# A change to a kernel

A Trainium2 kernel in raw Bass. Each change is traced through the code before it is run; then its result is given, and at the end why.

## The inputs

From the reference program:

~~~python
kernel_name = 'mk_decoder_preln_d1_seqx_r4_0e5453'
~~~

The reference program's inputs, by name, type and shape:

~~~text
x: float32 [8, 512, 256]
ctx_1024: float32 [8, 512, 256]
L0_attn_W_A: float32 [16, 256]
L0_attn_W_V: float32 [256, 256]
L0_attn_W_O: float32 [256, 256]
L0_attn_b_O: float32 [256]
L0_xattn_WK: float32 [256, 256]
L0_xattn_WV: float32 [256, 256]
L0_xattn_WQ: float32 [256, 256]
L0_ffn_router_w: float32 [256, 16]
L0_ffn_wg_r: float32 [16, 256, 64]
L0_ffn_wu_r: float32 [16, 256, 64]
L0_ffn_wd_r: float32 [16, 64, 256]
L0_ffn_wg_s: float32 [2, 256, 128]
L0_ffn_wu_s: float32 [2, 256, 128]
L0_ffn_wd_s: float32 [2, 128, 256]
~~~

## The kernel

This version passes the check below. Parts that the changes do not touch are left out, as marked.

~~~python
from contextlib import ExitStack
import concourse.bass as bass
from concourse import mybir
P = 128
ALU = mybir.AluOpType
ACT = mybir.ActivationFunctionType
AX = mybir.AxisListType
F32 = mybir.dt.float32
F16 = mybir.dt.float16
BF16 = mybir.dt.bfloat16
U32 = mybir.dt.uint32
I32 = mybir.dt.int32
B, S, E = 8, 512, 256
H, D = 16, 16
NE, MR = 16, 64
C = S // P
K2 = E // P
NSH = 2
PAIRS = NE * MR // P
MID = NSH + PAIRS
# ... lines 21 to 24 left out
SLOTS = 3
X_H = 256.0
X_W = 64.0
# ... lines 28 to 34 left out
X_MID = 16.0
TURNED = ["mix.0", "mix.1", "combT", "h2.0", "h2.1", "pt0", "pt1", "p0", "pt2", "p1", "pt3", "p2", "p3", "h3.0", "h3.1",
          "h1.0", "h1.1", "none"]
SCORE = ["z", "g0", "g1", "g2", "s0", "s1", "g3", "s2", "g4", "s3", "g5", "g6", "g7", "g8", "g9", "none"]
ROWS = ["logit", "v0", "v2", "u0", "o0", "o2", "u1", "u2", "u3", "u4", "u5", "u6", "u7", "u8", "u9", "none"]
AHEAD = 3
# ... lines 41 to 46 stand in the diff
        self.sem, self.per_round, self.before = sem, per_round, before
    def at(self, n, count):
        return n * self.per_round + (count + self.before)
class Banks:
    def __init__(self, order, banks, ready, taken):
        assert len(order) % 2 == 0
        self.order, self.banks = order, banks
        self.reached = {}
        n = len(order)
        self.ready, self.taken = Signal(ready, n, n), Signal(taken, n, n)
    def bank(self, use):
        return self.banks[self.order.index(use) % 2]
# ... lines 59 to 62 left out
    def is_taken(self, it, use):
        return self.taken.at(it, self.order.index(use) + 1)
    def is_free(self, it, use):
        return self.taken.at(it, self.order.index(use) - 1)
    def reach(self, eng, signal, it, use=None):
        key = (id(eng), signal is self.ready)
        at = self.reached.get(key, 0)
        to = len(self.order) if use is None else self.order.index(use)
        if to > at:
            eng.wait_ge(signal.sem, signal.at(it, at))
            eng.sem_inc(signal.sem, to - at)
        self.reached[key] = 0 if use is None else to + 1
# ... lines 75 to 77 left out
    def take(self, dve, it, use):
        self.reach(dve, self.taken, it, use)
# ... lines 80 to 86 left out
def decoder_layer(nc, x, xr, ctxT, wa, wv, wo, bo, wq, wk, wvx, rw, gu_s, wd_s, gu_r, wd_r, out):
    with ExitStack() as ctx:
        def sb(name, shape, dt=F32):
            return ctx.enter_context(nc.sbuf_tensor(name, shape, dt))
        def bank(name, shape=(P, 512), dt=F32):
            return ctx.enter_context(nc.psum_tensor(name, list(shape), dt))
        def sem(name):
            return ctx.enter_context(nc.semaphore(name))
        def sig(name, per_batch, before=0):
            return Signal(sem(name), per_batch, before)
# ... lines 97 to 105 left out
        w_d = sb("w_d", [P, 2, MID, E], F16)
# ... lines 107 to 126 left out
        toep = sb("toep", [P, 2, H, S], F16)
# ... lines 128 to 146 left out
        x_out = sb("x_out", [P, C, E])
# ... lines 148 to 152 left out
        l_shift = sb("l_shift", [P, C, NE])
        l_exp = sb("l_exp", [P, C, NE])
        e2_in = sb("e2_in", [P, C])
        e2 = sb("e2", [P, C])
# ... lines 157 to 164 left out
        combT = sb("combT", [NE, S])
        gated = sb("gated", [P, SLOTS, S])
        mid = sb("mid", [P, 2, SLOTS, S], F16)
# ... lines 168 to 192 left out
        staged, at = {}, 0
# ... lines 194 to 199 left out
                at += k * n
            staged[name] = flat.rearrange("p (k n) -> p k n", k=k)
        comb_rows = stage[:, 0:PAIRS * S].rearrange("p (q s) -> p q s", q=PAIRS)
# ... lines 203 to 208 stand in the diff
                  probT[:].rearrange("p a n (k e) -> p a (n k) e", e=E))]
        for n in range(3):
            q_v = [stage[:, 1024 * (2 * n + i):1024 * (2 * n + i + 1)].bitcast(F16) for i in range(2)]
# ... lines 212 to 214 left out
        turned = Banks(TURNED, [bank(f"turned{k}") for k in range(2)], sem("turned_ready"), sem("turned_taken"))
        score = Banks(SCORE, [bank(f"score{k}") for k in range(2)], sem("score_ready"), sem("score_taken"))
        rows = Banks(ROWS, [bank(f"rows{k}") for k in range(2)], sem("rows_ready"), sem("rows_taken"))
        wide = bank("wide", [P, 2, 512])
        comb_dram = nc.dram_tensor("comb_scratch", [NE, S], F32, kind="Internal").ap()
# ... lines 220 to 231 left out
        held = {eng.engine: sem(f"held_{n}") for n, eng in (("dve", nc.vector), ("pool", nc.gpsimd), ("sp", nc.sync))}
        x_loaded = sig("x_loaded", 16)
        xb_loaded = sig("xb_loaded", 16)
        c_loaded = [sem(f"c_loaded{n}") for n in range(B)]
        ctx_stored = [sem(f"ctx_stored{n}") for n in range(B)]
# ... lines 237 to 239 left out
        y_stored = sig("y_stored", 16, 16)
# ... lines 241 to 274 left out
        x_kept = sig("x_kept", 1, 1)
# ... lines 276 to 278 left out
        shifted = sig("shifted", 2)
        l_exped = sig("l_exped", 2)
        weighed = sig("weighed", 8)
        comb_stored = sig("comb_stored", 16)
        comb_loaded = [sig(f"comb_loaded{n}", 32) for n in range(2)]
        tanh_done = sig("tanh_done", MID)
        opened = sig("opened", PAIRS)
# ... lines 286 to 292 stand in the diff
            eng.sem_inc(held[eng.engine], 1)
        def backwards(row):
# ... lines 295 to 301 stand in the diff
                iteration(1, True, True, False, True)
            for it, c in CONTEXT_IN.items():
                iteration(it, True, True, True, True, c)
            with eng.Fori(2 + len(CONTEXT_IN), B - 1) as it:
# ... lines 306 to 312 stand in the diff
            return (pairs[n][1][:, half, 2 * (u - K2):2 * (u - K2) + 2].rearrange("p c e -> p (c e)"), X_VX / X_W)
        block = ctx.enter_context(nc.Block())
        @block.sync
        def _(sp):
            def load_x(b, turned_in=None):
                if turned_in is not None:
                    sp.wait_ge(turned.ready.sem, turned.is_ready(turned_in, "h1.1"))
                elif not isinstance(b, int) or b > 0:
                    sp.wait_ge(h1p_split.sem, h1p_split.at(b - 4, 1))
                sp.dma_start(x_in[:], xr[b].rearrange("(c p) e -> p c e", p=P)).then_inc(x_loaded.sem, 16)
            def load_residual(b):
                if not isinstance(b, int) or b > 0:
                    sp.wait_ge(rows.taken.sem, rows.is_taken(b, "o2"))
                sp.dma_start(x_bo[:], x[b].rearrange("(c p) e -> p c e", p=P)).then_inc(xb_loaded.sem, 16)
# ... lines 327 to 331 left out
            def move_h1(b):
                sp.wait_ge(rows.ready.sem, rows.is_ready(b - 1, "v2"))
# ... lines 334 to 336 left out
            def load_context(n):
                if n >= 2:
                    sp.wait_ge(c_split.sem, c_split.at(n - 2 if n < B - 1 else n - 1, K2))
                sp.dma_start(cT_ins[n], ctxT[n].rearrange("(k p) s -> p k s", p=P)).then_inc(c_loaded[n], 16)
            def store_context(n):
                sp.wait_ge(ctx_taken.sem, ctx_taken.at(n, UNITS))
                for dram, buf, inner in ((q_dram, pairs[n][0], "p a k s -> p (a k s)"),
                                         (v_dram, pairs[n][1], "p a c e -> p (a c e)")):
                    sp.dma_start(dram[n], buf.rearrange(inner)).then_inc(ctx_stored[n], 16)
            def fetch_context(it, b):
                if isinstance(b, int):
                    sp.wait_ge(ctx_stored[b], 32)
# ... lines 349 to 354 stand in the diff
                if name == "wk":
                    load_context(0)
                    sp.dma_start(b_o[:], bo.partition_broadcast(P)).then_inc(bo_loaded, 16)
                if name == "wo":
                    sp.wait_ge(const_made, 1)
                    sp.dma_start(z_dram.rearrange("b r s -> (b r) s")[:, 0:PAD].rearrange("(n p) s -> p n s", p=P),
# ... lines 361 to 363 left out
            def iteration(it, f, m, d, n, c=None):
                if m and d:
                    move_mix(it - 1)
                if f:
                    sp.wait_ge(z_split.sem, z_split.at(it, 1))
# ... lines 369 to 383 stand in the diff
                    load_residual(it)
                if f and m and not d:
                    load_context(4)
                    load_context(5)
                if f:
                    sp.wait_ge(z_stored.sem, z_stored.at(it, 16))
                    if not m:
                        sp.wait_ge(pads_stored, 16)
                    if m:
                        sp.wait_ge(mix_ready.sem, mix_ready.at(it - 1, 2))
                    for a in range(2):
                        src = z_dram[it, a * H:(a + 1) * H, PAD - P + 1:ZROW]
                        skewed = bass.AP(src.tensor, src.offset, [[1, P], [ZROW, H], [1, S]])
                        sp.dma_start(toep[:, a], skewed).then_inc(toep_loaded.sem, 16)
# ... lines 398 to 411 left out
                if c is not None:
                    store_context(c)
                    if c + 1 < B:
# ... lines 415 to 419 left out
                if d:
                    sp.wait_ge(y_taken.sem, y_taken.at(it - 2, 2))
                    sp.dma_start(out[it - 2].rearrange("(c p) e -> p c e", p=P), x_out[:]).then_inc(y_stored.sem, 16)
# ... lines 423 to 430 stand in the diff
            pool.memset(ident[:], 0.0).then_inc(const_made, 1)
            pool.memset(future[:], 0.0).then_inc(const_made, 1)
# ... lines 433 to 442 left out
            pool.sem_inc(x_kept.sem, 1)
            pool.sem_inc(mid_split.sem, MID)
            def reciprocal_deviation(b, n):
                hold(pool, aggr_done[n], aggr_done[n].at(b, 1))
                pool.tensor_scalar(var_eps[n][:], mean_var[n][:, :, 1], EPS, X_H ** -2, ALU.add,
# ... lines 448 to 457 stand in the diff
                for c in range(C):
                    last = pool.tensor_tensor(x_bo[:, c], x_bo[:, c], b_o[:], ALU.add)
# ... lines 460 to 465 left out
            def iteration(it, f, m, d, n, c=None):
                first = f and m and not d
                if f and not m:
                    part_context_columns(0)
                if m:
                    add_bias(it - 1)
                if c is not None:
                    part_context_columns(c)
                if d:
                    part_mid(it - 2, 0)
                if first:
                    part_context_columns(2)
                    part_context_columns(3)
                if m:
                    reciprocal_deviation(it - 1, 1)
                for j in range(MID):
                    if d and j:
                        part_mid(it - 2, j)
                    if f and not m and j == 2:
                        part_context_columns(1)
                    if first and j in (0, 2):
                        part_context_columns(4 + j // 2)
                    if n and j == (4 if d else 5 if m else 1):
                        reciprocal_deviation(it + 1, 0)
# ... lines 490 to 496 stand in the diff
            def part_weights(some):
                for i in some:
# ... lines 499 to 501 left out
                    act.activation(dst[:, 0, k, at], staged[name][:, k, at], ACT.Copy, scale=X_W).then_inc(w_hi, 1)
            def part_product():
                for k in range(K2):
                    act.wait_ge(qk_product, k + 1)
                    act.activation(w_qk[:, 0, k], wide[:, k, 0:E], ACT.Copy,
                                   scale=X_QK / (X_W * X_W * 16)).then_inc(qk_hi, 1)
            def part_turned(it, b, dst, hi, use):
                for k in range(K2):
                    act.wait_ge(turned.ready.sem, turned.is_ready(it, f"{use}.{k}"))
                    act.activation(dst[:, 0, k], turned.bank(f"{use}.{k}")[:], ACT.Copy).then_inc(hi.sem, 1)
            def part_h1(b):
# ... lines 513 to 515 left out
                act.activation(h1p[:, 0].rearrange("p k c e -> p c k e"), x_in[:].rearrange("p c (k e) -> p c k e", k=K2),
                               ACT.Copy).then_inc(h1p_hi.sem, 1)
# ... lines 518 to 525 left out
            def part_values(it, b, c):
                act.wait_ge(rows.ready.sem, rows.is_ready(it, f"v{c}"))
                act.activation(val[:, 0, c:c + 2].rearrange("p c e -> p (c e)"), rows.bank(f"v{c}")[:], ACT.Copy,
                               scale=X_V / (X_H * X_W)).then_inc(val_hi.sem, 1)
            def part_context_columns(n):
# ... lines 531 to 533 left out
                for k in range(K2):
                    act.activation(cTs[n % 2][:, 0, k], cT_ins[n][:, k], ACT.Copy).then_inc(c_hi.sem, 1)
            def part_context(n, units):
                if n in SAME_PAIR and 0 in units:
                    act.wait_ge(ctx_stored[SAME_PAIR[n]], 32)
                for u in units:
                    act.wait_ge(ctx_ready.sem, ctx_ready.at(n, u + 1))
                    dst, scale = context_unit(n, u, 0)
                    act.activation(dst, wide[:, u % 2], ACT.Copy, scale=scale).then_inc(ctx_hi.sem, 1)
            def exp_scores(it, b, c):
                act.wait_ge(score_maxed.sem, score_maxed.at(b, c + 1))
                n = P * (c + 1)
                act.activation(prob[:, c % 2, 0:n], score.bank(f"s{c}")[:, 0:n], ACT.Exp, bias=s_bias[:, c:c + 1],
                               scale=1 / (X_Q * X_H), accum_out=s_sum[:, c:c + 1]).then_inc(prob_ready.sem, 1)
            def part_prob(it, b, c):
                act.wait_ge(turned.ready.sem, turned.is_ready(it, f"pt{c}"))
# ... lines 550 to 563 stand in the diff
                act.wait_ge(score.taken.sem, score.is_taken(b, "z"))
                act.activation(z_parts[:, 0], z_exp[:], ACT.Copy, scale=z_rsum[:]).then_inc(z_hi.sem, 1)
            def keep_x(b):
                act.wait_ge(h_ready[2].sem, h_ready[2].at(b, 2))
                act.wait_ge(y_stored.sem, y_stored.at(b, 0))
                act.activation(x_out[:], x_res[:], ACT.Copy).then_inc(x_kept.sem, 1)
            def z_powers(b):
                act.wait_ge(z_maxed.sem, z_maxed.at(b, 2))
                act.activation(z_exp[:], backwards(score.bank("z")[0:H, :]), ACT.Exp, bias=z_bias[:],
                               scale=D ** -0.5 / (X_H * X_W), accum_out=z_sum[:]).then_inc(z_exped.sem, 1)
            def iteration(it, f, m, d, n, c=None):
# ... lines 575 to 577 left out
                    part_weights(range(10, 12))
                    part_context(1, (2, 3))
                    part_weights(range(12, len(pieces)))
# ... lines 581 to 589 stand in the diff
                for g in range(K2):
                    if first:
                        take_first_mix(g)
                    elif m:
# ... lines 594 to 651 left out
                if d:
                    part_mid(it - 2, MID - 1)
                if n and d:
                    z_powers(it + 1)
                elif n:
                    part_turned(it, it + 1, h1T, h1T_hi, "h1")
            part_weights(range(EARLY))
            part_turned(-1, 0, h1T, h1T_hi, "h1")
            part_product()
# ... lines 661 to 667 stand in the diff
            for banks in (score, rows):
                dve.sem_inc(banks.taken.sem, len(banks.order))
            for n in range(3):
                dve.sem_inc(h_ready[n].sem, 1)
            dve.sem_inc(y_taken.sem, 4)
            def part_weights(some):
                for i in some:
# ... lines 675 to 677 left out
                    dve.scalar_tensor_tensor(dst[:, 1, k, at], staged[name][:, k, at], X_W, dst[:, 0, k, at],
                                             ALU.mult, ALU.subtract).then_inc(w_lo, 1)
            def part_product():
                for k in range(K2):
                    dve.wait_ge(qk_hi, k + 1)
                    dve.scalar_tensor_tensor(w_qk[:, 1, k], wide[:, k, 0:E], X_QK / (X_W * X_W * 16), w_qk[:, 0, k],
                                             ALU.mult, ALU.subtract).then_inc(qk_lo, 1)
# ... lines 685 to 694 left out
            def normalise(b, it, n, src, dst):
                if n:
                    dve.wait_ge(turned.ready.sem, turned.was_ready(it, f"h{n + 1}.1"))
# ... lines 698 to 726 left out
            def part_values(it, b, c):
                rows.take(dve, it, f"v{c}")
                dve.wait_ge(val_hi.sem, val_hi.at(b, c // 2 + 1))
                dve.scalar_tensor_tensor(val[:, 1, c:c + 2].rearrange("p c e -> p (c e)"), rows.bank(f"v{c}")[:],
                                         X_V / (X_H * X_W), val[:, 0, c:c + 2].rearrange("p c e -> p (c e)"),
                                         ALU.mult, ALU.subtract).then_inc(rows.taken.sem, 1)
# ... lines 733 to 739 left out
            def score_max(it, b, c):
                score.take(dve, it, f"s{c}")
                dve.wait_ge(score.ready.sem, score.is_ready(it, f"s{c}"))
# ... lines 743 to 745 left out
                dve.tensor_scalar(s_bias[:, c:c + 1], s_nmax[:, c:c + 1], 1 / (X_Q * X_H), None,
                                  ALU.mult).then_inc(score_maxed.sem, 1)
            def score_sum(it, b, c):
                dve.wait_ge(prob_ready.sem, prob_ready.at(b, c + 1))
                dve.tensor_scalar(s_scaled[:, c:c + 1], s_sum[:, c:c + 1], X_P * X_VX, None,
                                  ALU.mult).then_inc(prob_scaled.sem, 1)
                dve.wait_ge(prob_scaled.sem, prob_scaled.at(b, c + 1))
                dve.reciprocal(s_rsum[:, c:c + 1], s_scaled[:, c:c + 1]).then_inc(score.taken.sem, 1)
            def part_prob(it, b, c):
                turned.take(dve, it, f"pt{c}")
                dve.wait_ge(probT_hi.sem, probT_hi.at(b, c + 1))
                n = P * (c + 1)
                dve.scalar_tensor_tensor(probT[:, 1, c % 2, 0:n], turned.bank(f"pt{c}")[:, 0:n], X_P,
                                         probT[:, 0, c % 2, 0:n], ALU.mult, ALU.subtract).then_inc(turned.taken.sem, 1)
            def attended(it, c):
                turned.take(dve, it, f"p{c}")
                dve.wait_ge(score.taken.sem, score.is_taken(it, f"s{c}"))
# ... lines 763 to 792 stand in the diff
                dve.tensor_scalar(logit[:], rows.bank("logit")[:, 0:C * NE].rearrange("p (c e) -> p c e", c=C),
                                  1 / (X_H * X_W), None, ALU.mult).then_inc(rows.taken.sem, 1)
                hold(dve, rows.taken, rows.is_taken(it, "logit"))
                for c in range(C):
                    last = dve.max(top[:, c], logit[:, c])
                last.then_inc(topped.sem, 1)
                hold(dve, topped, topped.at(b, 1))
                for c in range(C):
                    last = dve.max_index(top_i[:, c], top[:, c], logit[:, c])
                last.then_inc(top_found.sem, 1)
                dve.tensor_tensor(e2_in[:], top[:, :, 1], top[:, :, 0], ALU.subtract).then_inc(shifted.sem, 1)
                dve.tensor_tensor(l_shift[:], logit[:], top[:, :, 0:1].to_broadcast([P, C, NE]),
                                  ALU.subtract).then_inc(shifted.sem, 1)
                dve.wait_ge(top_found.sem, top_found.at(b, 1))
                dve.tensor_copy(top_f[:], top_i[:, :, 0:2]).then_inc(weighed.sem, 1)
            def z_invert(b):
                dve.wait_ge(z_exped.sem, z_exped.at(b, 1))
                dve.tensor_scalar(z_scaled[:], z_sum[:], 1 / X_Z, None, ALU.mult).then_inc(z_summed.sem, 1)
                dve.wait_ge(z_summed.sem, z_summed.at(b, 1))
                dve.reciprocal(z_rsum[:], z_scaled[:]).then_inc(score.taken.sem, 1)
# ... lines 813 to 816 left out
            def weigh(b):
                dve.wait_ge(l_exped.sem, l_exped.at(b, 2))
                dve.reduce_sum(l_sum[:], l_exp[:], AX.X).then_inc(weighed.sem, 1)
                dve.tensor_scalar(w_one[:], e2[:], 1.0, None, ALU.add).then_inc(weighed.sem, 1)
                dve.wait_ge(weighed.sem, weighed.at(b, 3))
                dve.scalar_tensor_tensor(w_den[:], l_sum[:], 1e-9, w_one[:], ALU.mult, ALU.add).then_inc(weighed.sem, 1)
                dve.wait_ge(weighed.sem, weighed.at(b, 4))
                dve.reciprocal(w_1[:], w_den[:]).then_inc(weighed.sem, 1)
                dve.wait_ge(weighed.sem, weighed.at(b, 5))
                dve.tensor_tensor(w_2[:], w_1[:], e2[:], ALU.mult).then_inc(weighed.sem, 1)
            def combine(b):
                dve.wait_ge(weighed.sem, weighed.at(b, 6))
                for c in range(C):
                    dve.tensor_scalar(comb1[:, c], expert_no[:], top_f[:, c, 0:1], w_1[:, c:c + 1],
                                      ALU.is_equal, ALU.mult)
                    last = dve.tensor_scalar(comb2[:, c], expert_no[:], top_f[:, c, 1:2], w_2[:, c:c + 1],
                                             ALU.is_equal, ALU.mult)
                last.then_inc(weighed.sem, 1)
                dve.wait_ge(weighed.sem, weighed.at(b, 7))
                dve.tensor_tensor(comb[:], comb1[:], comb2[:], ALU.add).then_inc(weighed.sem, 1)
            def take_comb(it):
                turned.take(dve, it, "combT")
                dve.wait_ge(turned.ready.sem, turned.is_ready(it, "combT"))
                dve.tensor_copy(combT[:], turned.bank("combT")[0:NE, :]).then_inc(turned.taken.sem, 1)
# ... lines 841 to 846 left out
            def iteration(it, f, m, d, n, c=None):
# ... lines 848 to 855 left out
                if d:
                    turned.take(dve, it, "combT")
                    route(it, it - 2)
                if f and (not d or c == 6):
                    z_max(it)
                if f and not first and (not d or c == 6):
# ... lines 862 to 873 stand in the diff
                    part_mix(it - 1, 0)
                if d:
                    combine(it - 2)
# ... lines 877 to 897 left out
                if m:
                    dve.wait_ge(x_biased.sem, x_biased.at(it - 1, 1))
                    dve.wait_ge(x_kept.sem, x_kept.at(it - 2, 1))
                    for k in range(0, C, 2):
                        rows.take(dve, it, f"o{k}")
                        dve.wait_ge(rows.ready.sem, rows.is_ready(it, f"o{k}"))
                        dve.scalar_tensor_tensor(x_res[:, k:k + 2],
                                                 rows.bank(f"o{k}")[:].rearrange("p (c e) -> p c e", c=2),
                                                 1 / (X_MIX * X_W), x_bo[:, k:k + 2], ALU.mult,
                                                 ALU.add).then_inc(rows.taken.sem, 1)
# ... lines 908 to 964 left out
                if not d:
                    for banks in (score, rows):
                        banks.reach(dve, banks.taken, it)
                else:
                    rows.reach(dve, rows.taken, it)
                if m:
                    part_turned(it, it - 1, h3T, h3T_hi, "h3")
                if n and d:
                    score.reach(dve, score.taken, it)
                    z_max(it + 1)
                elif n:
                    part_turned(it, it + 1, h1T, h1T_hi, "h1")
# ... lines 977 to 988 stand in the diff
            part_weights(range(2, EARLY))
            part_turned(-1, 0, h1T, h1T_hi, "h1")
            turned.reach(dve, turned.taken, -1)
# ... lines 992 to 998 stand in the diff
            for banks in (score, rows):
                pe.sem_inc(banks.ready.sem, len(banks.order))
            pe.wait_ge(const_made, 9)
            def turn(it, use, src):
                for k in range(K2):
                    turned.fill(pe, it, f"{use}.{k}")
                    for c in range(C):
                        last = pe.transpose(turned.bank(f"{use}.{k}")[:, P * c:P * c + P], src[:, c, P * k:P * k + P],
                                            ident[:])
                    last.then_inc(turned.ready.sem, 1)
            def turn_halves(it, use, src, made, b):
# ... lines 1010 to 1012 left out
                for c in range(C):
                    if c % 2 == 0:
                        pe.wait_ge(made.sem, made.at(b, c // 2 + 1))
                    for k in range(K2):
                        last = pe.transpose(turned.bank(f"{use}.{k}")[:, P * c:P * c + P], src[:, c, P * k:P * k + P],
                                            ident[:])
                        if c == C - 1:
                            last.then_inc(turned.ready.sem, 1)
            def project(it, use, src, w):
# ... lines 1022 to 1027 left out
                last.then_inc(rows.ready.sem, 1)
# ... lines 1029 to 1071 left out
            def z_product(b):
# ... lines 1073 to 1076 left out
                last.then_inc(score.ready.sem, 1)
            def toeplitz(it, b, g):
                if g == 0:
                    pe.wait_ge(toep_loaded.sem, toep_loaded.at(b, 32))
                    pe.wait_ge(rows.taken.sem, rows.is_taken(it - 1, "v2"))
                pe.wait_ge(y_taken.sem, y_taken.at(b, g - 3))
# ... lines 1083 to 1090 left out
            def scores(it, c):
                n = P * (c + 1)
                to = score.bank(f"s{c}")
# ... lines 1094 to 1097 left out
                pe.matmul(to[:, n - P:n], ident16[:], future[:], start=False, stop=True,
                          skip_group_check=True).then_inc(score.ready.sem, 1)
            def turn_probs(it, b, c):
                turned.fill(pe, it, f"pt{c}")
                pe.wait_ge(prob_ready.sem, prob_ready.at(b, c + 1))
                for t in range(c + 1):
                    last = pe.transpose(turned.bank(f"pt{c}")[:, P * t:P * t + P], prob[:, c % 2, P * t:P * t + P],
                                        ident[:])
                last.then_inc(turned.ready.sem, 1)
            def attend(it, c):
                turned.fill(pe, it, f"p{c}")
                pe.wait_ge(turned.taken.sem, turned.is_taken(it, f"pt{c}"))
                for t in range(c + 1):
# ... lines 1111 to 1119 stand in the diff
                                            parts(w_gu, k, slice(2 * P * j + at, 2 * P * j + at + P)),
                                            parts(h3T, k, slice(None)), start=(k == 0), stop=(k == K2 - 1))
                    last.then_inc(banks.ready.sem, 1)
            def turn_comb(it):
                turned.fill(pe, it, "combT")
                pe.wait_ge(weighed.sem, weighed.at(it - 2, 8))
# ... lines 1126 to 1142 stand in the diff
                    z_product(it)
                if f and d:
                    project(it, "v0", h1T, w_v)
                if m:
                    pe.wait_ge(ctx_taken.sem, ctx_taken.at(1 if first else 5 if c == 6 else 6 if c == 7 else B - 1, UNITS))
# ... lines 1148 to 1158 left out
                if d and m:
                    turn_comb(it)
                if d:
                    gate_up(it, 0)
                if m:
                    project_mix(it, first)
                if c is not None:
# ... lines 1166 to 1183 stand in the diff
                    turn_halves(it, "h2", h2, h_ready[1], it - 1)
                if d and m:
                    down(it - 2, 1)
                if m:
# ... lines 1188 to 1190 left out
                    pe.wait_ge(turned.taken.sem, turned.is_taken(it, "h2.1"))
                    scores(it, 0)
                    scores(it, 1)
                for j in range(AHEAD, MID):
# ... lines 1195 to 1206 left out
                    if first and j in CONTEXT_AT:
                        context(*CONTEXT_AT[j])
                    if d and m and j <= C:
# ... lines 1210 to 1217 stand in the diff
                    down(it - 2, MID - 3)
                if n and d:
                    score.reach(pe, score.ready, it)
                    pe.wait_ge(h1T_moved.sem, h1T_moved.at(it - 2, 16))
                    z_product(it + 1)
                elif n:
                    pe.wait_ge(h_ready[0].sem, h_ready[0].at(it + 1, 2))
# ... lines 1225 to 1231 stand in the diff
                if d:
# ... lines 1233 to 1241 stand in the diff
            pe.wait_ge(w_lo, EARLY)
            for n in range(K2):
                for k in range(K2):
                    last = three_passes(pe, wide[:, n, 0:E], parts(w_q, k, slice(P * n, P * n + P)),
                                        parts(w_k, k, slice(None)), start=(k == 0), stop=(k == K2 - 1))
# ... lines 1247 to 1249 left out
            iteration(0, True, False, False, True)
            iteration(1, True, True, False, True)
            pe.wait_ge(w_lo, len(pieces))
            for it, c in CONTEXT_IN.items():
                iteration(it, True, True, True, True, c)
            with pe.Fori(2 + len(CONTEXT_IN), B - 1) as it:
# ... lines 1256 to 1262 stand in the diff
    import numpy as np
    import concourse.bacc as bacc
# ... lines 1265 to 1293 left out
~~~

## The check

Each version is built for the chip and then run in the instruction-level simulator with its race detector on. The run must end, and the outputs must be finite and agree with the reference within bounds. A version can fail by a data race, a semaphore race, a deadlock, NaN or inf, wrong values, a read of memory that it has not written, or a refusal by the build. The simulator fills memory that was never written with NaN and refuses most reads of bytes that still belong to an earlier tile. The race detector takes semaphore waits and drains, with what follows from them, as order. Queue order serves between TensorE's matmuls and transposes, except in the row-tile case below; on another engine it does not order a compute instruction's write after an earlier compute instruction's read, whatever the distance. It also counts as data races, when nothing orders them, two engines on one PSUM bank and 32-partition quadrant, reads included; two matmuls from different row tiles of one tiling mode into one bank and quadrant; and two Pool instructions in which different Q7 cores both read or both write the same 16 partitions, the cores being counted from each operand's start partition. A wait on an engine's compute instruction covers its earlier compute instructions. Most reads of SBUF or PSUM bytes last written under another tensor's name are refused, padding included.

## Change 1, to the kernel above

~~~diff
--- before.py
+++ after.py
@@ -41,6 +41,7 @@
 CONTEXT_AT = {4: (3, (0, 1)), 5: (3, (2, 3)), 6: (4, (0, 1)), 7: (4, (2, 3)), 8: (5, (0, 1, 2, 3))}
 SAME_PAIR = {5: 2, 6: 4, 7: 6}
 CONTEXT_IN = {2: 6, 3: 7}
+LATE_AFTER = {5: (2,), 6: (3,), 7: (4, 5), 8: (6, 7), 9: (8, 9)}
 UNITS = 4
 class Signal:
     def __init__(self, sem, per_round, before=0):
@@ -203,6 +204,7 @@
         cT_ins = 4 * [cT_in[:], mid[:].rearrange("p a j s -> p (a j s)").bitcast(F32)[:, 0:K2 * S]
                   .rearrange("p (k s) -> p k s", k=K2)]
         cT_ins[7] = cT_in[:]
+        toep_flat = toep[:].rearrange("p a h s -> p (a h s)")
         cTs = [cT[:], w_q_k[:].rearrange("p w a k e -> p (w a k e)").rearrange("p (a k s) -> p a k s", a=2, k=K2)]
         pairs = [(qT[:], vx[:]),
                  (mixT_by_k[:].rearrange("p k a s -> p (k a s)").rearrange("p (a k s) -> p a k s", a=2, k=K2),
@@ -286,7 +288,7 @@
         gated_done = sig("gated_done", MID)
         mid_hi = sig("mid_hi", MID)
         mid_split = sig("mid_split", MID, MID)
-        y_ready = sig("y_ready", 1)
+        y_ready = sig("y_ready", 2)
         y_taken = sig("y_taken", 2, 4)
         def hold(eng, signal, value):
             eng.wait_ge(signal.sem, value)
@@ -295,7 +297,7 @@
             return row.rearrange("p (c t) -> p c t", t=P)[:, :, ::-1]
         def parts(t, *index):
             return [t[(slice(None), a, *index)] for a in range(2)]
-        def iterations(eng, iteration, start=1):
+        def iterations(eng, iteration, finish, start=1):
             if start <= 0:
                 iteration(0, True, False, False, True)
             if start <= 1:
@@ -306,7 +308,16 @@
                 iteration(it, True, True, True, True)
             iteration(B - 1, True, True, True, False)
             iteration(B, False, True, True, False)
-            iteration(B + 1, False, False, True, False)
+            finish(B + 1, B - 1)
+        def gate_slot(j, late):
+            if late and j >= NSH:
+                return toep_flat[:, 0:PAIRS * 2 * S].bitcast(F32)[:, (j - NSH) * S:(j - NSH + 1) * S]
+            return gated[:, j % SLOTS]
+        def mid_slot(j, half, late):
+            if late and j >= NSH:
+                at = PAIRS * 2 * S + ((j - NSH) * 2 + half) * S
+                return toep_flat[:, at:at + S]
+            return mid[:, half, j % SLOTS]
         def context_unit(n, u, half):
             if u < K2:
                 return pairs[n][0][:, half, u], X_Q / X_QK
@@ -349,6 +360,22 @@
                 sp.wait_ge(turned.ready.sem, turned.is_ready(it, "p3"))
                 sp.dma_start(qT[:].rearrange("p a k s -> p (a k s)"), q_dram[b]).then_inc(ctx_loaded.sem, 16)
                 sp.dma_start(vx[:].rearrange("p a c e -> p (a c e)"), v_dram[b]).then_inc(ctx_loaded.sem, 16)
+            def spread_comb(it, b):
+                sp.wait_ge(turned.taken.sem, turned.is_taken(it, "combT"))
+                sp.dma_start(comb_dram, combT[:]).then_inc(comb_stored.sem, 16)
+                sp.wait_ge(comb_stored.sem, comb_stored.at(b, 16))
+                for at in range(0, PAIRS, PAIRS // 2):
+                    for g in range(2):
+                        rows_of = bass.AP(comb_dram.tensor, comb_dram.offset + (2 * at + g) * S,
+                                          [[0, MR], [2 * S, PAIRS // 2], [1, S]])
+                        sp.dma_start(comb_rows[MR * g:MR * g + MR, at:at + PAIRS // 2], rows_of)\
+                            .then_inc(comb_loaded[2 * at // PAIRS].sem, 16)
+            def finish(it, b):
+                spread_comb(it, b)
+                for g in range(2):
+                    sp.wait_ge(y_taken.sem, y_taken.at(b, g + 1))
+                    sp.dma_start(out[b, 2 * P * g:2 * P * g + 2 * P].rearrange("(c p) e -> p c e", p=P),
+                                 x_out[:, 2 * g:2 * g + 2]).then_inc(y_stored.sem, 16)
             load_x(0)
             for n, (name, src, _, _, _) in enumerate(loads):
                 sp.dma_start(staged[name], src.rearrange("(k p) n -> p k n", p=P)).then_inc(w_loaded[n], 16)
@@ -369,15 +396,7 @@
                     sp.dma_start(z_dram[it, :, PAD:ZROW].rearrange("(a h) s -> h a s", a=2),
                                  z_parts[:]).then_inc(z_stored.sem, 16)
                 if d:
-                    sp.wait_ge(turned.taken.sem, turned.is_taken(it, "combT"))
-                    sp.dma_start(comb_dram, combT[:]).then_inc(comb_stored.sem, 16)
-                    sp.wait_ge(comb_stored.sem, comb_stored.at(it - 2, 16))
-                    for at in range(0, PAIRS, PAIRS // 2):
-                        for g in range(2):
-                            rows_of = bass.AP(comb_dram.tensor, comb_dram.offset + (2 * at + g) * S,
-                                              [[0, MR], [2 * S, PAIRS // 2], [1, S]])
-                            sp.dma_start(comb_rows[MR * g:MR * g + MR, at:at + PAIRS // 2], rows_of)\
-                                .then_inc(comb_loaded[2 * at // PAIRS].sem, 16)
+                    spread_comb(it, it - 2)
                 if d and n:
                     load_x(it + 1, 1 if c == 6 else None)
                 if f and d:
@@ -423,8 +442,8 @@
             iteration(0, True, False, False, True)
             iteration(1, True, True, False, True)
             sp.wait_ge(w_lo, len(pieces))
-            iterations(sp, iteration, 2)
-            sp.wait_ge(y_stored.sem, y_stored.at(B, 0))
+            iterations(sp, iteration, finish, 2)
+            sp.wait_ge(y_stored.sem, y_stored.at(B, 16))
         @block.gpsimd
         def _(pool):
             pool.memset(zeros16[:], 0.0).then_inc(const_made, 1)
@@ -448,10 +467,13 @@
                                    ALU.mult).then_inc(eps_added[n].sem, 1)
                 pool.wait_ge(eps_added[n].sem, eps_added[n].at(b, 1))
                 pool.tensor_tensor(rstd[n][:], var_eps[n][:], minus_half[:], ALU.pow).then_inc(rstd_done[n].sem, 1)
-            def part_mid(b, j):
+            def part_mid(b, j, late=False):
                 pool.wait_ge(mid_hi.sem, mid_hi.at(b, j + 1))
-                pool.tensor_tensor(mid[:, 1, j % SLOTS], gated[:, j % SLOTS], mid[:, 0, j % SLOTS],
+                pool.tensor_tensor(mid_slot(j, 1, late), gate_slot(j, late), mid_slot(j, 0, late),
                                    ALU.subtract).then_inc(mid_split.sem, 1)
+            def finish(it, b):
+                for j in range(MID):
+                    part_mid(b, j, late=True)
             def add_bias(b):
                 pool.wait_ge(bo_loaded, 16)
                 pool.wait_ge(xb_loaded.sem, xb_loaded.at(b, 16))
@@ -490,7 +512,7 @@
                     if m and j == (8 if first else 6):
                         reciprocal_deviation(it - 1, 2)
             reciprocal_deviation(0, 0)
-            iterations(pool, iteration, 0)
+            iterations(pool, iteration, finish, 0)
         @block.scalar
         def _(act):
             act.sem_inc(y_stored.sem, 16)
@@ -550,14 +572,31 @@
                 n = P * (c + 1)
                 act.activation(probT[:, 0, c % 2, 0:n], turned.bank(f"pt{c}")[:, 0:n], ACT.Copy,
                                scale=X_P).then_inc(probT_hi.sem, 1)
-            def tanh(it, b, j):
-                act.wait_ge(mid_split.sem, mid_split.at(b, j + 1 - SLOTS))
+            def tanh(it, b, j, late=False):
+                if not late or j < NSH:
+                    act.wait_ge(mid_split.sem, mid_split.at(b, j + 1 - SLOTS))
                 act.wait_ge(score.ready.sem, score.is_ready(it, f"g{j}"))
-                act.activation(gated[:, j % SLOTS], score.bank(f"g{j}")[:], ACT.Tanh,
+                act.activation(gate_slot(j, late), score.bank(f"g{j}")[:], ACT.Tanh,
                                scale=0.5 / (X_H * X_W)).then_inc(tanh_done.sem, 1)
-            def part_mid(b, j):
+            def part_mid(b, j, late=False):
                 act.wait_ge(gated_done.sem, gated_done.at(b, j + 1))
-                act.activation(mid[:, 0, j % SLOTS], gated[:, j % SLOTS], ACT.Copy).then_inc(mid_hi.sem, 1)
+                act.activation(mid_slot(j, 0, late), gate_slot(j, late), ACT.Copy).then_inc(mid_hi.sem, 1)
+            def powers(b):
+                act.wait_ge(shifted.sem, shifted.at(b, 2))
+                act.activation(e2[:], e2_in[:], ACT.Exp).then_inc(l_exped.sem, 1)
+                act.activation(l_exp[:], l_shift[:], ACT.Exp).then_inc(l_exped.sem, 1)
+            def finish(it, b):
+                powers(b)
+                tanh(it, b, 0, late=True)
+                keep_x(b)
+                tanh(it, b, 1, late=True)
+                part_mid(b, 0, late=True)
+                tanh(it, b, 2, late=True)
+                part_mid(b, 1, late=True)
+                for j in range(AHEAD, MID):
+                    tanh(it, b, j, late=True)
+                    for i in LATE_AFTER.get(j, ()):
+                        part_mid(b, i, late=True)
             def part_z(b):
                 if not isinstance(b, int) or b > 0:
                     act.wait_ge(z_stored.sem, z_stored.at(b, 0))
@@ -581,9 +620,7 @@
                 if f and d and c != 6:
                     part_z(it)
                 if d:
-                    act.wait_ge(shifted.sem, shifted.at(it - 2, 2))
-                    act.activation(e2[:], e2_in[:], ACT.Exp).then_inc(l_exped.sem, 1)
-                    act.activation(l_exp[:], l_shift[:], ACT.Exp).then_inc(l_exped.sem, 1)
+                    powers(it - 2)
                 if f and not first and (not d or c == 6):
                     z_powers(it)
                     part_z(it)
@@ -661,7 +698,7 @@
             part_weights(range(EARLY, MIDDLE))
             part_context_columns(0)
             iteration(0, True, False, False, True)
-            iterations(act, iteration)
+            iterations(act, iteration, finish)
         @block.vector
         def _(dve):
             turned.begin(dve, turned.taken, "h1.0")
@@ -763,30 +800,57 @@
                 dve.wait_ge(turned.ready.sem, turned.is_ready(it, f"p{c}"))
                 dve.scalar_tensor_tensor(x_res[:, c], turned.bank(f"p{c}")[:, 0:E], s_rsum[:, c:c + 1], x_res[:, c],
                                          ALU.mult, ALU.add).then_inc(turned.taken.sem, 1)
-            def open_gate(it, b, j):
-                to = gated[:, j % SLOTS]
+            def open_gate(it, b, j, late=False):
+                to = gate_slot(j, late)
                 score.take(dve, it, f"g{j}")
                 rows.take(dve, it, f"u{j}")
                 dve.wait_ge(tanh_done.sem, tanh_done.at(b, j + 1))
                 dve.scalar_tensor_tensor(to, to, 1.0, score.bank(f"g{j}")[:], ALU.add,
                                          ALU.mult).then_inc(score.taken.sem, 1)
                 dve.wait_ge(score.taken.sem, score.is_taken(it, f"g{j}"))
-                if j >= NSH:
+                if j >= NSH and not late:
                     loaded = comb_loaded[2 * (j - NSH) // PAIRS]
                     dve.wait_ge(loaded.sem, loaded.at(b, 32))
                     dve.tensor_tensor(to, to, comb_rows[:, j - NSH], ALU.mult).then_inc(opened.sem, 1)
-            def pass_gate(it, b, j):
-                to = gated[:, j % SLOTS]
-                if j >= NSH:
+            def pass_gate(it, b, j, late=False):
+                to = gate_slot(j, late)
+                if j >= NSH and not late:
                     dve.wait_ge(opened.sem, opened.at(b, j - NSH + 1))
                 dve.wait_ge(rows.ready.sem, rows.is_ready(it, f"u{j}"))
                 dve.scalar_tensor_tensor(to, to, X_MID / (2 * (X_H * X_W) ** 2), rows.bank(f"u{j}")[:], ALU.mult,
                                          ALU.mult).then_inc(rows.taken.sem, 1)
+                if j >= NSH and late:
+                    return
                 dve.wait_ge(rows.taken.sem, rows.is_taken(it, f"u{j}"))
                 dve.sem_inc(gated_done.sem, 1)
-            def gate(it, b, j):
-                open_gate(it, b, j)
-                pass_gate(it, b, j)
+            def weigh_gate(it, b, j):
+                loaded = comb_loaded[2 * (j - NSH) // PAIRS]
+                dve.wait_ge(loaded.sem, loaded.at(b, 32))
+                dve.wait_ge(rows.taken.sem, rows.is_taken(it, f"u{j}"))
+                to = gate_slot(j, True)
+                dve.tensor_tensor(to, to, comb_rows[:, j - NSH], ALU.mult).then_inc(gated_done.sem, 1)
+            def gate(it, b, j, late=False):
+                open_gate(it, b, j, late)
+                pass_gate(it, b, j, late)
+            def add_y(b):
+                dve.wait_ge(x_kept.sem, x_kept.at(b, 1))
+                for g in range(2):
+                    dve.wait_ge(y_ready.sem, y_ready.at(b, g + 1))
+                    dve.scalar_tensor_tensor(
+                        x_out[:, 2 * g:2 * g + 2], wide[:, g].rearrange("p (c e) -> p c e", c=2),
+                        1 / (X_MID * X_W), x_out[:, 2 * g:2 * g + 2], ALU.mult, ALU.add).then_inc(y_taken.sem, 1)
+            def finish(it, b):
+                turned.take(dve, it, "combT")
+                route(it, b)
+                gate(it, b, 0, late=True)
+                weigh(b)
+                combine(b)
+                take_comb(it)
+                for j in range(1, MID):
+                    gate(it, b, j, late=True)
+                    for i in LATE_AFTER.get(j, ()):
+                        weigh_gate(it, b, i)
+                add_y(b)
             def route(it, b):
                 rows.take(dve, it, "logit")
                 dve.wait_ge(rows.ready.sem, rows.is_ready(it, "logit"))
@@ -862,12 +926,6 @@
                     z_invert(it)
                 if f and not first:
                     part_z(it)
-                if d and not m:
-                    score.take(dve, it, "g0")
-                    rows.take(dve, it, "u0")
-                    gate(it, it - 2, 0)
-                    score.take(dve, it, "g1")
-                    rows.take(dve, it, "u1")
                 if d:
                     weigh(it - 2)
                 if d and m:
@@ -977,12 +1035,7 @@
                 for banks in (turned, score) if d and not n else (turned,):
                     banks.reach(dve, banks.taken, it)
                 if d:
-                    dve.wait_ge(x_kept.sem, x_kept.at(it - 2, 1))
-                    dve.wait_ge(y_ready.sem, y_ready.at(it - 2, 1))
-                    for g in range(2):
-                        dve.scalar_tensor_tensor(
-                            x_out[:, 2 * g:2 * g + 2], wide[:, g].rearrange("p (c e) -> p c e", c=2),
-                            1 / (X_MID * X_W), x_out[:, 2 * g:2 * g + 2], ALU.mult, ALU.add).then_inc(y_taken.sem, 1)
+                    add_y(it - 2)
             x_statistics(0)
             part_weights(range(2))
             normalise(0, -1, 0, x_in, x_in)
@@ -992,7 +1045,7 @@
             part_product()
             part_weights(range(EARLY, MIDDLE))
             iteration(0, True, False, False, True)
-            iterations(dve, iteration)
+            iterations(dve, iteration, finish)
         @block.tensor
         def _(pe):
             turned.begin(pe, turned.ready, "h1.0")
@@ -1111,9 +1164,9 @@
                     last = three_passes(pe, turned.bank(f"p{c}")[:, 0:E], parts(probT, c % 2, slice(P * t, P * t + P)),
                                         parts(vx, t, slice(None)), start=(t == 0), stop=(t == c))
                 last.then_inc(turned.ready.sem, 1)
-            def gate_up(it, j):
+            def gate_up(it, j, late=False):
                 halves = ((0, score, f"g{j}"), (P, rows, f"u{j}"))
-                for at, banks, use in halves[::-1] if j == AHEAD else halves:
+                for at, banks, use in halves[::-1] if j == AHEAD and not late else halves:
                     banks.fill(pe, it, use)
                     for k in range(K2):
                         last = three_passes(pe, banks.bank(use)[:],
@@ -1126,17 +1179,38 @@
                 for c in range(C):
                     last = pe.transpose(turned.bank("combT")[0:NE, P * c:P * c + P], comb[:, c], ident[:])
                 last.then_inc(turned.ready.sem, 1)
-            def down(b, j):
+            def down(b, j, late=False):
                 pe.wait_ge(mid_split.sem, mid_split.at(b, j + 1))
+                halves = [mid_slot(j, a, late) for a in range(2)]
                 for c in range(C):
                     last = three_passes(pe, wide[:, c // 2, E * (c % 2):E * (c % 2) + E],
-                                        parts(mid, j % SLOTS, slice(P * c, P * c + P)), parts(w_d, j, slice(None)),
+                                        [half[:, P * c:P * c + P] for half in halves], parts(w_d, j, slice(None)),
                                         start=(j == 0 and c % 2 == 0), stop=(j == MID - 1), skip_group_check=True)
-                if j == MID - 1:
-                    last.then_inc(y_ready.sem, 1)
+                    if j == MID - 1 and c % 2:
+                        last.then_inc(y_ready.sem, 1)
+            def finish(it, b):
+                gate_up(it, 0, late=True)
+                gate_up(it, 1, late=True)
+                gate_up(it, 2, late=True)
+                turn_comb(it)
+                pe.wait_ge(y_taken.sem, y_taken.at(b, 0))
+                down(b, 0, late=True)
+                gate_up(it, 3, late=True)
+                gate_up(it, 4, late=True)
+                down(b, 1, late=True)
+                gate_up(it, 5, late=True)
+                gate_up(it, 6, late=True)
+                down(b, 2, late=True)
+                gate_up(it, 7, late=True)
+                down(b, 3, late=True)
+                gate_up(it, 8, late=True)
+                down(b, 4, late=True)
+                gate_up(it, 9, late=True)
+                for j in range(5, MID):
+                    down(b, j, late=True)
             def iteration(it, f, m, d, n, c=None):
                 first = f and m and not d
-                if d and (not f or c == 6):
+                if c == 6:
                     logits(it)
                 if f and (not d or c == 6):
                     pe.wait_ge(turned.taken.sem, turned.is_taken(it - 1, "h1.1"))
@@ -1166,18 +1240,12 @@
                     context(c, range(UNITS))
                 if d:
                     gate_up(it, 1)
-                if d and not m:
-                    turn_comb(it)
-                    pe.wait_ge(y_taken.sem, y_taken.at(it - 2, 0))
-                    down(it - 2, 0)
                 if d and m:
                     if c is not None:
                         pe.wait_ge(ctx_taken.sem, ctx_taken.at(c, UNITS))
                     down(it - 2, 0)
                 if d:
                     gate_up(it, 2)
-                if d and not m:
-                    down(it - 2, 1)
                 if first:
                     context(2, range(UNITS))
                 if m:
@@ -1210,8 +1278,6 @@
                         down(it - 2, j - 1)
                     if d and (C + 1 if m else AHEAD) < j < MID - 1:
                         down(it - 2, j - 2)
-                if d and not m:
-                    down(it - 2, MID - 3)
                 if m:
                     turn_halves(it, "h3", h3, h_ready[2], it - 1)
                 if d and m:
@@ -1225,7 +1291,7 @@
                     turn(it, "h1", x_in)
                 if d:
                     down(it - 2, MID - 2)
-                if n and d:
+                if d:
                     turned.reach(pe, turned.ready, it)
                     rows.reach(pe, rows.ready, it)
                     logits(it + 1)
@@ -1233,9 +1299,11 @@
                     down(it - 2, MID - 1)
                 if f and not m:
                     context(1, range(UNITS))
-                if not (n and d):
+                if not d:
                     for banks in (turned, rows, score):
                         banks.reach(pe, banks.ready, it)
+                elif not n:
+                    score.reach(pe, score.ready, it)
             pe.wait_ge(h_ready[0].sem, h_ready[0].at(0, 2))
             turn(-1, "h1", x_in)
             turned.reach(pe, turned.ready, -1)
@@ -1256,7 +1324,7 @@
                 iteration(it, True, True, True, True)
             iteration(B - 1, True, True, True, False)
             iteration(B, False, True, True, False)
-            iteration(B + 1, False, False, True, False)
+            finish(B + 1, B - 1)
 def kernel(x, ctx_1024, L0_attn_W_A, L0_attn_W_V, L0_attn_W_O, L0_attn_b_O, L0_xattn_WK, L0_xattn_WV,
            L0_xattn_WQ, L0_ffn_router_w, L0_ffn_wg_r, L0_ffn_wu_r, L0_ffn_wd_r, L0_ffn_wg_s, L0_ffn_wu_s,
            L0_ffn_wd_s):
~~~

### Trace

1. The diff, hunk by hunk.
   - `LATE_AFTER` is a table of delayed gates. `toep_flat` is a flat view of `toep`.
   - `y_ready` goes from 1 to 2 per round.
   - `iterations` ends in `finish(B + 1, B - 1)`. `gate_slot` and `mid_slot` send j >= 2 to `toep` bytes.
   - SP: `spread_comb` is factored out. `finish` stores `x_out` in two halves. The final wait becomes `y_stored.at(B, 16)`.
   - Pool: `part_mid` takes `late`, and `finish` runs ten of them.
   - ACT: `tanh` drops the `mid_split` wait for late j >= 2. `powers` and `finish` are new.
   - DVE: `open_gate` and `pass_gate` skip the comb multiply when late, and `weigh_gate` does it. `add_y` and `finish` are new. The `d and not m` block of takes is removed from `iteration`.
   - PE: `gate_up` order at j = 3, `down` with late slots, and a new `finish`. `logits(it + 1)` now runs for every d, and the end-of-iteration reaches change.

2. Sizes. PAIRS = 16*64/128 = 8 and MID = 10. `toep` holds 2*16*512 = 16384 fp16 elements per partition. Gate slots take 8*2*512 = 8192 of them, which is 4096 fp32. The last mid slot, j=9 half 1, starts at 8192 + 15*512 = 15872 and ends at 16384. The fit is exact, with no overlap. The view belongs to `toep` itself, so no other tensor's name is involved.

3. Are the last Toeplitz reads finished before ACT writes `toep`? ACT waits for `score.is_ready(it, f"g{j}")`, incremented by a PE matmul issued after iteration B's Toeplitz work. MATMULs complete in program order by the Trainium skill's TensorE page. That increment covers the reads.

4. Slot 0 of `gated`: `mid_split.at(b, -2)` asks for parts 0..7 of the previous round, while j=9 also used slot 0. PE runs `down(it - 2, MID - 1)`, which waits for `mid_split.at(b, 10)`, before the next `gate_up(it, 0)`. Its g0 ready increment orders the tanh after Pool's last read.

5. y and store counts. `y_ready` gets one increment at c=1 and one at c=3, two per round, which agrees with `sig("y_ready", 2)`. `y_stored` starts with 16 by ACT, and rounds 0..6 add 7*16. The last round adds 32, giving 160. `at(8, 16)` = 8*16 + 32 = 160, the full total.

6. `gated_done` in finish: two `sem_inc` for j = 0, 1, then `weigh_gate` 2, 3, 4, 5, 6, 7, 8, 9 in table order. That makes ten, in the order in which ACT's `part_mid` waits.

7. Rows banks in round it = 9. `ROWS` indices are logit 0, v0 1, v2 2, u0 3, o0 4, o2 5, u1 6, u2 7. `is_free(it, use)` is `taken.at(it, index - 1)`. For u0 it asks for 2, for u1 it asks for 5 and for u2 it asks for 6. The body of `fill` is left out; `is_free` is the printed test made for it, since two banks alternate and u1 (bank 0) follows o0 (bank 0).

8. DVE by hand on `rows.taken`, round-relative. Iteration B ends with `rows.reach(dve, rows.taken, it)`, so the round starts at 0.
   - `route`: `rows.take(dve, it, "logit")` adds nothing, and the scaled copy makes it 1. PE's logits were issued at the end of iteration B, so this passes.
   - `gate(it, b, 0)`: `rows.take(u0)` has at=1, to=3 and adds 2, making 3. `pass_gate` increments once, making 4.
   - `weigh(b)` and `combine(b)` touch only `weighed` and `l_exped`. `take_comb(it)` touches only `turned` and waits for `turned.is_ready(it, "combT")`.
   - The next rows reach, `rows.take(u1)` with at=4 and to=6, is in `gate(it, b, 1)`, after `take_comb`.
   So `rows.taken` stands at 4 while DVE waits for combT.

9. PE by hand. `finish` issues `gate_up` 0, 1, 2 and then `turn_comb(it)`.
   - `gate_up(0)`: g0 is index 1 and needs 0; u0 needs 2, met by DVE's take of u0.
   - `gate_up(1)`: g1 is score index 2 and needs 1, met by `score.take(g0)`, which passes z. Then the fill of u1 needs `rows.taken` at 5, but it is 4.
   `turn_comb` stands behind this wait in PE's queue.

10. Can something else supply the fifth increment? o0 and o2 are passed over only by DVE's reach. In `finish` no other engine increments `rows.taken`, and between `gate(…0…)` and `take_comb` no printed line takes from rows. The removed block had exactly `rows.take(dve, it, "u1")` after `gate(it, it - 2, 0)` and before `weigh`, making rows 6. That take is gone from the path.

11. Could DVE proceed without PE? `take_comb` needs combT ready. `turned.take(combT)` precedes it and only advances `taken`. The ready increment comes from `last.then_inc(turned.ready.sem, 1)` in `turn_comb`; combT's own index on the ready side is not skipped by a reach, because reach stops at the use. So DVE waits for PE's `turn_comb`, PE waits for DVE's reach past o0, and neither moves.

12. Remaining places. The score side alone would be fine: g2 is index 3 and needs 2, met by g0's take. `gate_up(2)` before `turn_comb` adds a second blocked fill, since u2 needs 6. ACT waits behind g2, and SP waits for the combT take, which never comes. No race shows in the finish lines before this point.

13. Weighing: the toep reuse, the counters and the store split hold. The cycle does not depend on timing: PE at u1's fill (rows.taken 4 < 5) and DVE at combT ready. One unseen piece is the body of `fill`, whose wait is what `is_free` expresses. The forecast is a hang in the last round, on every schedule.

Verdict before the run: it deadlocks (chance of passing: 4 in 100).

### Result

The version deadlocked.

~~~text
DeadlockException: Deadlock detected!
simulate(): machine quiescent with 62 timeline(s) still parked — deadlock:
  core 0 I-1492: parked on SemWait { wait: SyncWait { sync_type: semaphore, id: 102, ant_name: Some("score_ready"), wait_mode: sem_ge_imm, wait_value: Some(164), wait_reg: None }, receive_overhead_ns: 8 }
  core 0 I-340: parked on SemWait { wait: SyncWait { sync_type: semaphore, id: 101, ant_name: Some("turned_taken"), wait_mode: sem_ge_imm, wait_value: Some(183), wait_reg: None }, receive_overhead_ns: 0 }
  core 0 I-3484: parked on SemWait { wait: SyncWait { sync_type: semaphore, id: 100, ant_name: Some("turned_ready"), wait_mode: sem_ge_imm, wait_value: Some(183), wait_reg: None }, receive_overhead_ns: 7 }
[cut]
~~~

## Trying a fix

Steps 8 to 11 found this cycle. In round 9, `score_ready` 164 (144 + 16 + 4) is ACT at g2; `turned_taken` 183 is SP and `turned_ready` 183 DVE, both at combT. A take of u1 before `weigh` supplies counts 5 and 6.

~~~diff
--- before.py
+++ after.py
@@ -844,4 +844,5 @@
                 route(it, b)
                 gate(it, b, 0, late=True)
+                rows.take(dve, it, "u1")
                 weigh(b)
                 combine(b)
~~~

The take lifts `rows.taken` from 4 to 6, which frees u1 (5) and u2 (6), so PE reaches `turn_comb`. The later take inside `gate(1)` finds 7 recorded and adds nothing, so totals hold. g3 to g9 and u3 to u9, traced by hand with `LATE_AFTER`, find their counts. The risk is a race in the `finish` code that the hang hid, or a left-out body such as `fill` that differs from what is assumed. Chance of passing: 86 in 100.

The patched version passed the check.

The run bears out the cycle and the reading of `fill` on which the counts rest. The printed lines of the deadlock message do not show PE's own wait at u1, so that end of the cycle rests on the counts and on this pass. The patched version was not run on a chip. The patch cures the fault: it moves the skip past o0 and o2 ahead of `weigh`, adds no wait on another engine and gives up no part of the change. Issuing `turn_comb(it)` before `gate_up(it, 1, late=True)` would likely also break the cycle, but would put two gates behind the routing weights.

## Why change 1 failed

The rule comes from the code's own counts: the taking engine must pass over the unused bank uses that a fill counts before it waits for work that the filling engine has queued behind that fill. Before the change, `rows.take(dve, it, "u1")` stood ahead of `weigh` in the `d and not m` block and did so. The same semaphore waits would never be met on a chip either, so the kernel would hang there; that is not run.

The trace in hindsight. The forecast before the run was right. Steps 8 to 11 decided it, and their counts hold when recounted, as do 160 for the final store and 16384 for the end of the last mid slot. Step 7 rested on the left-out body of `fill`, stated as such; the patched version, whose only addition is the skip of 2, supports that reading by passing. Step 12's second blocked fill, u2, is the same fault: the patched version keeps PE's order, and its count of 6 meets that wait too. Two steps are loose on points that did not decide the forecast. In step 12 `score.take` for g0 brings the score count only to 1; the increment of `open_gate` for g0 makes the 2 that g2 needs. In step 1 only `open_gate` skips the comb multiply; `pass_gate` skips the wait on `opened` and, for late j >= 2, the increment of `gated_done`. The pass also bears out the `toep` reuse in the simulator.

To carry over. When the tail of a loop is rewritten as its own function and a block of bank takes is removed, go to each point where the taking engine waits for the filling engine, and check that every fill queued ahead of the awaited work finds its count in the increments made before that point.
